# A change to a kernel

A Trainium2 kernel in raw Bass. Each change is traced through the code before it is run; then its result is given, and at the end why.

## The inputs

The reference program's inputs, by name, type and shape:

~~~text
x: float32 [6250, 128]
src: int32 [206250]
dst: int32 [206250]
edge_attr_2: float32 [206250, 2]
edge_attr_5: float32 [206250, 5]
edge_weight: float32 [206250]
L0_gnn_Wk: float32 [128, 128]
L0_gnn_bk: float32 [128]
L0_gnn_Wq: float32 [128, 128]
L0_gnn_bq: float32 [128]
L0_gnn_Wv: float32 [128, 128]
L0_gnn_bv: float32 [128]
L0_gnn_rel_att: float32 [8, 16]
L0_gnn_rel_msg: float32 [8, 16, 16]
L1_gnn_Wm1: float32 [128, 5]
L1_gnn_bm1: float32 [128]
L1_gnn_Wm2: float32 [128, 128]
L1_gnn_bm2: float32 [128]
L1_gnn_Wm3: float32 [128, 128]
L1_gnn_bm3: float32 [128]
L1_gnn_ln_g: float32 [256]
L1_gnn_ln_b: float32 [256]
L1_gnn_Wu1: float32 [214, 256]
L1_gnn_bu1: float32 [214]
L1_gnn_Wu2: float32 [172, 214]
L1_gnn_bu2: float32 [172]
L1_gnn_Wu3: float32 [128, 172]
L1_gnn_bu3: float32 [128]
L2_gnn_W_lin: float32 [128, 128]
L2_gnn_att: float32 [4, 32]
L2_gnn_W_eb: float32 [4, 1]
L2_gnn_bias: float32 [128]
L2_gnn_W_res: float32 [128, 128]
L3_gnn_weight: float32 [128, 4, 32]
L3_gnn_att_weight: float32 [4, 64]
L3_gnn_bias: float32 [128]
~~~

## The kernel

This version passes the check below. Parts that the changes do not touch are left out, as marked.

~~~python
from contextlib import ExitStack
import concourse.bass as bass
from concourse import mybir
ALU = mybir.AluOpType
ACT = mybir.ActivationFunctionType
F32 = mybir.dt.float32
I32 = mybir.dt.int32
BF16 = mybir.dt.bfloat16
AX = mybir.AxisListType
P = 128
N = 6250
E = 206250
D = 128
NB = -(-N // P) + 1
NBX = NB + 2
NP = NB * P
EC = -(-E // P)
EP = EC * P
RUNS = 4
RUN = EC // RUNS
assert RUN * RUNS == EC
ELAST = E - (P - 1) * EC
CH = 6
REC = 8
GROW = CH * REC
U = 4
SLAB = 512
SLABS = -(-(E // CH + 2 * NB + 4 * U) // SLAB)
NCMAX = SLABS * SLAB
LEAD = 3
MX = 6 * CH
# ... lines 32 to 37 left out
BIG = 1.0e30
FLOOR = -1.0e29
RESET = -2.0e29
HUGE = 3.0e38
EPS = 1e-5
U1, U2 = 214, 172
class Tick:
    def __init__(self, sem, by=1):
        self.sem, self.by, self.n = sem, by, 0
# ... lines 47 to 50 left out
def program(nc, dbg, x, src, dst, ea2, ea5, ew, w, out):
    ctx = ExitStack()
    with ctx:
        def sb(name, shape, dt=F32):
            return ctx.enter_context(nc.sbuf_tensor(name, shape, dt))
        def phase(stage, *args):
            with nc.cleanup_on_exit():
                stage(nc, t, s, *args)
        def dram(name, shape, dt=F32):
            return nc.dram_tensor(name, shape, dt, kind="Internal").ap()
# ... lines 61 to 95 left out
def prep(nc, t, s, dst, src, ew, ea2, ea5, x):
    with ExitStack() as ctx:
        def sb(name, shape, dt=F32):
            return ctx.enter_context(nc.sbuf_tensor(name, shape, dt))
        def sem(name):
            return nc.alloc_semaphore(name)
        W = EC + CH - 1
        Q = 52
        NQ = EC // Q
# ... lines 105 to 139 left out
        ps = ctx.enter_context(nc.psum_tensor("ps_prep", [P, 4, 512], F32))
# ... lines 141 to 151 left out
        def overlapped(a, width):
            return bass.AP(tensor=a.tensor, offset=0, ap=[[EC * width, P - 1], [1, W * width]])
        block = ctx.enter_context(nc.Block())
        @block.vector
        def _(v):
# ... lines 157 to 243 left out
        def _(p):
            nc.gpsimd.iota(fi[:], [[1, P]], base=0, channel_multiplier=0, allow_small_or_imprecise_dtypes=True).then_inc(iotas, 1)
            nc.gpsimd.iota(pi[:], [[1, 1]], base=0, channel_multiplier=1, allow_small_or_imprecise_dtypes=True).then_inc(iotas, 1)
            nc.gpsimd.iota(nval[:], [[P, NB]], base=0, channel_multiplier=1, allow_small_or_imprecise_dtypes=True).then_inc(iotas, 1)
            p.wait_ge(dst_out, 16)
            p.wait_ge(vec.sem, at["cii"])
            for b in range(NB):
                if b >= 4:
                    p.wait_ge(vec.sem, at["fine", b - 4])
                nc.gpsimd.indirect_dma_start(out=drow[:, b % 4, :], out_offset=None, in_=t["dstf"],
                                             in_offset=bass.IndirectOffsetOnAxis(ap=cii[:, b:b + 1], axis=0),
                                             ).then_inc(got_row[b % 4], 16)
            p.wait_ge(vec.sem, at["info"])
            p.wait_ge(x_in, 32)
            for b in range(NB):
                nc.gpsimd.indirect_dma_start(out=t["info"], out_offset=bass.IndirectOffsetOnAxis(ap=ranki[:, b:b + 1], axis=0),
                                             in_=info[:, b, :], in_offset=None).then_inc(sorted_out, 16)
        @block.tensor
        def _(pe):
            pe.wait_ge(vec.sem, at["dstr"])
            for r in range(RUNS):
                e = (r + 1) * RUN - 1
                mm = nc.tensor.matmul(ps[:, 0, r * P:(r + 1) * P], dstr[:, e:e + 1].to_broadcast([P, P]), s["ident"][:], start=True, stop=True)
            mat(mm)
            pe.wait_ge(vec.sem, at["ptr"])
            nc.tensor.matmul(ps[:, 1, 0:NB], sh1[:], ptr[:, 0:NB], start=True, stop=False)
            mat(nc.tensor.matmul(ps[:, 1, 0:NB], sh2[:], ptr[:, 1:NB + 1], start=False, stop=True))
            pe.wait_ge(vec.sem, at["cum", NB - 1])
            mat(nc.tensor.matmul(ps[:, 0, 0:P], oneb[:], cum[:, NB, :], start=True, stop=True))
            for g in range(-(-NB // 4)):
                if g >= 2:
                    pe.wait_ge(vec.sem, at["pre", g - 2])
                for j in range(min(4, NB - 4 * g)):
                    b = 4 * g + j
                    nc.tensor.matmul(ps[:, 2 + g % 2, j * P:(j + 1) * P], oneb[:], cum[:, b, :], start=True, stop=False)
                    last = nc.tensor.matmul(ps[:, 2 + g % 2, j * P:(j + 1) * P], ltri[:], oh[:, b, :], start=False, stop=True)
                mat(last)
        @block.scalar
        def _(a):
            a.wait_ge(ld_edge, 16 * 8)
            a.wait_ge(vec.sem, at["reduced"])
            for q in range(NQ):
                if q >= 2:
                    a.wait_ge(rows_out[q % 2], 16 * (q // 2))
                o = rowq[:, q % 2, :, :].rearrange("p e (j c) -> p e j c", c=REC)
                def span(tile, width, c, n):
                    return bass.AP(tensor=tile[:].tensor, offset=q * Q * width + c,
                                   ap=[[W * width, P], [width, Q], [width, CH], [1, n]])
                nc.scalar.activation(o[:, :, :, 0:1], span(srci, 1, 0, 1), ACT.Copy)
                nc.scalar.activation(o[:, :, :, 1:2], span(wgt, 1, 0, 1), ACT.Copy)
                nc.scalar.activation(o[:, :, :, 2:3], span(at2, 2, 0, 1), ACT.Copy)
                nc.scalar.activation(o[:, :, :, 3:8], span(at5, 5, 0, 5), ACT.Copy).then_inc(piece, 1)
        @block.sync
        def _(sp):
            sp.wait_ge(vec.sem, at["pad_dst"])
            sp.dma_start(dsti[0:P - 1, :], bass.AP(tensor=dst.tensor, offset=0, ap=[[EC, P - 1], [1, EC]])).then_inc(ld_dst, 16)
            sp.dma_start(dsti[P - 1:P, 0:ELAST], bass.AP(tensor=dst.tensor, offset=(P - 1) * EC, ap=[[ELAST, 1], [1, ELAST]])).then_inc(ld_dst, 16)
            sp.wait_ge(vec.sem, at["pads"])
            for a, tile, wd in ((src, srci[:], 1), (ew, wgt[:], 1), (ea2, at2[:].rearrange("p a b -> p (a b)"), 2),
                                (ea5, at5[:].rearrange("p a b -> p (a b)"), 5)):
                sp.dma_start(tile[0:P - 1, :], overlapped(a, wd)).then_inc(ld_edge, 16)
                sp.dma_start(tile[P - 1:P, 0:ELAST * wd], bass.AP(tensor=a.tensor, offset=(P - 1) * EC * wd, ap=[[ELAST * wd, 1], [1, ELAST * wd]])).then_inc(ld_edge, 16)
            sp.wait_ge(vec.sem, at["dstr"])
            sp.dma_start(t["dstf"].rearrange("(p r) e -> p (r e)", r=RUNS), dstr[:]).then_inc(dst_out, 16)
            whole = N // P
            sp.dma_start(info[:, 0:whole, 0:D], x[0:whole * P, :].rearrange("(b p) d -> p b d", p=P)).then_inc(x_in, 16)
            sp.dma_start(info[0:N - whole * P, whole, 0:D], x[whole * P:N, :]).then_inc(x_in, 16)
            recs = t["recs"].rearrange("(p e) w -> p e w", p=P)
            for q in range(NQ):
                sp.wait_ge(piece, q + 1)
                sp.dma_start(recs[:, q * Q:(q + 1) * Q, :], rowq[:, q % 2, :, :]).then_inc(rows_out[q % 2], 16)
            sp.wait_ge(sorted_out, 16 * NB)
            back = t["info"].rearrange("(b p) c -> p b c", p=P)
            sp.dma_start(infp[:], back[:, :, D:D + 4]).then_inc(info_in, 16)
            sp.dma_start(s["xp"][:, 0:NB, :], back[:, :, 0:D]).then_inc(info_in, 16)
            sp.wait_ge(info_in, 32)
            sp.wait_ge(rows_out[0], 16 * (-(-NQ // 2)))
            sp.wait_ge(rows_out[1], 16 * (NQ // 2))
def chunk_tables(nc, t, s):
    with ExitStack() as ctx:
        def sb(name, shape, dt=F32):
            return ctx.enter_context(nc.sbuf_tensor(name, shape, dt))
        def sem(name):
            return nc.alloc_semaphore(name)
# ... lines 328 to 338 left out
        after = sb("after", [NB, 1])
# ... lines 340 to 348 left out
        ps = ctx.enter_context(nc.psum_tensor("ps_tab", [P, 6, 512], F32))
# ... lines 350 to 358 left out
        at = {}
        block = ctx.enter_context(nc.Block())
        VS = 9
        @block.vector
# ... lines 363 to 413 left out
        def _(p):
            nc.gpsimd.iota(fi[:], [[1, SLAB]], base=0, channel_multiplier=0, allow_small_or_imprecise_dtypes=True).then_inc(iotas, 1)
            nc.gpsimd.iota(pi[:], [[1, 1]], base=0, channel_multiplier=1, allow_small_or_imprecise_dtypes=True).then_inc(iotas, 1)
            p.wait_ge(vec.sem, at["counts"])
            slabs = p.value_load(s["cnt"][0:1, 1:2], min_val=1, max_val=SLABS)
            p.wait_ge(slab_out, slabs * 32 + 16)
        @block.tensor
        def _(pe):
            mat(nc.tensor.transpose(ps[0:NB, 0, 0:P], s["ptrp"][:], s["ident"][:]))
            mat(nc.tensor.transpose(ps[0:NB, 1, 0:P], s["degp"][:], s["ident"][:]))
            pe.wait_ge(vec.sem, at["first_in"])
            nc.tensor.matmul(ps[0:NB, 2, 0:1], lowtri[:], nch[:], start=True, stop=True)
            mat(nc.tensor.matmul(ps[0:1, 3, 0:1], s["ones"][0:NB, 0:1], nch[:], start=True, stop=True))
            pe.wait_ge(vec.sem, at["counts"])
            slabs = pe.value_load(s["cnt"][0:1, 1:2], min_val=1, max_val=SLABS)
            with pe.Fori(0, slabs) as k:
                pe.wait_ge(slab_hot, k + 1)
                pe.wait_ge(slab_v, k * VS + 2)
                nc.tensor.matmul(ps[:, 0, :], ptrT[:], one[:], start=True, stop=False)
                nc.tensor.matmul(ps[:, 0, :], chs[:], jj[:], start=False, stop=True)
                nc.tensor.matmul(ps[:, 1, :], degT[:], one[:], start=True, stop=False)
                nc.tensor.matmul(ps[:, 1, :], mch[:], jj[:], start=False, stop=True)
                nc.tensor.matmul(ps[:, 2, :], s["ones"][0:NB, :], jj[:], start=True, stop=True)
                nc.tensor.matmul(ps[:, 3, :], pib[:], one[:], start=True, stop=True).then_inc(slab_mat, 1)
        @block.sync
        def _(sp):
            sp.wait_ge(vec.sem, at["counts"])
            sp.dma_start(t["blk"][:, 0:LEAD], lead[:, 0:LEAD]).then_inc(slab_out, 16)
            sp.wait_ge(slab_out, 16)
            slabs = sp.value_load(s["cnt"][0:1, 1:2], min_val=1, max_val=SLABS)
            with sp.Fori(0, slabs) as k:
                to_tab = sp.snap(k * (4 * SLAB))
                to_blk = sp.snap(k * SLAB + LEAD)
                sp.wait_ge(slab_ready, k + 1)
                sp.dma_start(t["tab"][:, bass.ds(to_tab, 4 * SLAB)], tab[:].rearrange("p c w -> p (c w)")).then_inc(slab_out, 16)
                sp.dma_start(t["blk"][:, bass.ds(to_blk, SLAB)], blk[:]).then_inc(slab_out, 16)
def row_stats(nc, v, st6, mv, done, width):
    def step(ins, n):
        ins.then_inc(done, 1)
        v.wait_ge(done, n)
# ... lines 454 to 461 left out
def project_rows(nc, t, s, layer, w):
    with ExitStack() as ctx:
        def sb(name, shape, dt=F32):
            return ctx.enter_context(nc.sbuf_tensor(f"{name}_{layer}", shape, dt))
        def sem(name):
            return nc.alloc_semaphore(f"{name}_{layer}")
# ... lines 468 to 477 left out
        RR = 5
        UN = 2 * RR
# ... lines 480 to 485 left out
        ps_t = ctx.enter_context(nc.psum_tensor(f"ps_t_{layer}", [P, 2, 512], F32))
        ps_r = ctx.enter_context(nc.psum_tensor(f"ps_r_{layer}", [P, 2, 512], F32))
        ps_w = ctx.enter_context(nc.psum_tensor(f"ps_w_{layer}", [P, 512], F32))
# ... lines 489 to 505 left out
        ld_n = [0]
        block = ctx.enter_context(nc.Block())
        @block.sync
        def _(sp):
# ... lines 510 to 512 left out
            def spread(a):
                return bass.AP(tensor=a.tensor, offset=0, ap=[[0, P], [1, D]])
# ... lines 515 to 569 left out
                do(nc.vector.tensor_scalar(rb[:, 0:heads], hmask[:], col[:, 0:1], 0.6, ALU.mult, ALU.mult), "w0")
                v.wait_ge(mat.sem, 1)
                do(nc.vector.tensor_copy(rhs[:, D:D + H2], ps_w[:, 0:H2]), "w1")
            else:
                do(nc.vector.tensor_scalar(rb[:, 0:heads], hmask[:], col[:, 0:1], None, ALU.mult))
                do(nc.vector.tensor_scalar(rb[:, heads:], hmask[:], col[:, 1:2], None, ALU.mult), "w0")
                v.wait_ge(mat.sem, 1)
                do(nc.vector.tensor_copy(rhs[:, D:D + 2 * H2], ps_w[:, 0:2 * H2]), "w1")
            if layer != 0:
                for u in range(RR):
                    do(nc.vector.memset(rows[:, u, 0:V2].rearrange("p (h k) -> p h k", h=H2)[:, :, K2:], 1.0))
            v.wait_ge(var_ok, 1)
            do(nc.vector.reciprocal(rstd[:], rstd[:]))
            def normalise(b, u):
                nc.vector.tensor_scalar(xn[:, u, :], s["xp"][:, bass.ds(b, 1), :].rearrange("p a b -> p (a b)"),
                                        mv[:, bass.ds(b, 1), 0:1].rearrange("p a b -> p (a b)"),
                                        rstd[:, bass.ds(b, 1)], ALU.subtract, ALU.mult).then_inc(xn_ready, 1)
            normalise(0, 0)
            normalise(1, 1)
            v.sem_inc(evacuated, 2)
            v.sem_inc(product, 2)
            with v.Fori(0, NB // UN) as i:
                for u in range(UN):
                    b = i * UN + u
                    m, q = u % 2, u % RR
                    v.wait_ge(turned, b + 1)
                    normalise(b + 2, m)
                    v.wait_ge(product, b + 3)
                    v.wait_ge(row_out[q], i * 32 + (16 if u < RR else 32))
                    r, pr = rows[:, q, :], ps_r[:, m, :]
                    nc.vector.tensor_copy(idx[:, q:q + 1], s["nid"][:, bass.ds(b, 1)])
                    if layer == 0:
                        nc.vector.tensor_tensor(r[:, 0:D + H0], pr[:, 0:D + H0], bias[:, 0:D + H0], ALU.add)
                        nc.vector.tensor_tensor(
                            r[:, D + H0:].rearrange("p (h k) -> p h k", h=H0)[:, :, 0:K0],
                            pr[:, D + H0:2 * D + H0].rearrange("p (h k) -> p h k", h=H0),
                            bias[:, D + H0:2 * D + H0].rearrange("p (h k) -> p h k", h=H0), ALU.add).then_inc(row_ready, 1)
                        nc.vector.tensor_tensor(s["tgt"][:, bass.ds(b, 1), :].rearrange("p a b -> p (a b)"),
                                                pr[:, 2 * D + H0:3 * D + H0], bias[:, 2 * D + H0:], ALU.add).then_inc(evacuated, 1)
                        continue
                    vals = r[:, 0:V2].rearrange("p (h k) -> p h k", h=H2)[:, :, 0:K2]
                    nc.vector.tensor_copy(vals, pr[:, 0:D].rearrange("p (h k) -> p h k", h=H2))
                    if layer == 2:
                        nc.vector.tensor_copy(r[:, V2:], pr[:, D:D + H2]).then_inc(row_ready, 1)
                        nc.vector.tensor_copy(s["tgt"][:, bass.ds(b, 1), :].rearrange("p a b -> p (a b)"), pr[:, 0:D])
                        nc.vector.tensor_copy(s["tsc"][:, bass.ds(b, 1), :].rearrange("p a b -> p (a b)"), pr[:, D:D + H2])
                        nc.vector.tensor_tensor(s["xp"][:, bass.ds(b, 1), :].rearrange("p a b -> p (a b)"),
                                                s["xp"][:, bass.ds(b, 1), :].rearrange("p a b -> p (a b)"),
                                                pr[:, D + H2:cols], ALU.add).then_inc(evacuated, 1)
                    else:
                        nc.vector.tensor_copy(r[:, V2:], pr[:, D + H2:D + 2 * H2]).then_inc(row_ready, 1)
                        nc.vector.tensor_copy(s["tsc"][:, bass.ds(b, 1), :].rearrange("p a b -> p (a b)"),
                                              pr[:, D:D + H2]).then_inc(evacuated, 1)
        @block.scalar
        def _(a):
            a.wait_ge(vec.sem, at["w0"])
            a.wait_ge(stats2, 6)
            nc.scalar.activation(rstd[:], mv[:, :, 1], ACT.Sqrt, bias=s["eps"][:, 0:1]).then_inc(var_ok, 1)
            with a.Fori(0, NB // UN) as i:
                for u in range(UN):
                    m = u % 2
                    a.wait_ge(turned, i * UN + u + 1)
                    a.wait_ge(product, i * UN + u + 1)
                    nc.scalar.activation(hT[:, m, :], ps_t[:, m, 0:P], ACT.Relu).then_inc(h_ready, 1)
        @block.tensor
        def _(pe):
            pe.wait_ge(vec.sem, at["w0"])
            if layer == 0:
                nc.tensor.matmul(ps_w[:, 0:H0], nat[:, 0, :], rb[:, 0:H0], start=True, stop=True)
                nc.tensor.matmul(ps_w[:, H0:D + H0], nat[:, 1, :], mix[:], start=True, stop=True)
                o = D + H0
                nc.tensor.matmul(ps_w[:, o:o + H0], col[:, 1:2].to_broadcast([P, P]), rb[:, 0:H0], start=True, stop=True)
                mat(nc.tensor.matmul(ps_w[:, o + H0:o + H0 + D], col[:, 2:3].to_broadcast([P, P]), mix[:], start=True, stop=True))
            elif layer == 2:
                mat(nc.tensor.matmul(ps_w[:, 0:H2], nat[:, 0, :], rb[:, 0:H2], start=True, stop=True))
            else:
                mat(nc.tensor.matmul(ps_w[:, 0:2 * H2], nat[:, 0, :], rb[:], start=True, stop=True))
            pe.wait_ge(vec.sem, at["w1"])
            def turn(b, u):
                pe.wait_ge(xn_ready, b + 1)
                nc.tensor.transpose(ps_t[:, u, 0:P], xn[:, u, :], s["ident"][:]).then_inc(turned, 1)
            turn(0, 0)
            turn(1, 1)
            with pe.Fori(0, NB // UN) as i:
                for u in range(UN):
                    b = i * UN + u
                    m = u % 2
                    pe.wait_ge(h_ready, b + 1)
                    pe.wait_ge(evacuated, b + 1)
                    nc.tensor.matmul(ps_r[:, m, 0:cols], hT[:, m, :], rhs[:], start=True, stop=True).then_inc(product, 1)
                    turn(b + 2, m)
        @block.gpsimd
        def _(p):
            nc.gpsimd.iota(hp[:], [[-hk, heads]], base=0, channel_multiplier=1, allow_small_or_imprecise_dtypes=True).then_inc(iotas, 1)
            for u in range(RR):
                p.dma_start(credit[:, 4 * u:4 * u + 4], t["info"][0:P, D:D + 4]).then_inc(row_out[u], 16)
            with p.Fori(0, NB // UN) as i:
                for u in range(UN):
                    q = u % RR
                    p.wait_ge(row_ready, i * UN + u + 1)
                    p.sem_inc(passed, 1)
                    nc.gpsimd.indirect_dma_start(out=t[f"row{layer}"], out_offset=bass.IndirectOffsetOnAxis(ap=idx[:, q:q + 1], axis=0),
                                                 in_=rows[:, q, :], in_offset=None).then_inc(row_out[q], 16)
            for q in range(RR):
                p.wait_ge(row_out[q], 16 + 16 * (NB // RR))
def block_numbers(nc, engine, t, i, n, first):
    _, values = nc.values_load_multi_w_load_instructions(
        t["blk"][0:1, bass.ds(i * U + (LEAD + first), n)], engines=(engine,), min_val=0, max_val=NB - 1,
        skip_runtime_bounds_check_because="the table was made on this chip from comparisons with the blocks' first chunks")
    return values
def flat(ap):
    return ap.rearrange("p a b -> p (a b)")
def edges_layer0(nc, t, s, w):
    with ExitStack() as ctx:
        def sb(name, shape, dt=F32):
            return ctx.enter_context(nc.sbuf_tensor(f"{name}_e0", shape, dt))
        def sem(name):
            return nc.alloc_semaphore(f"{name}_e0")
        R = 4
        assert R == U
        assert V0 == ROW2
        HID = CH * P
        tab = sb("tab", [P, R, 4], I32)
        rec = sb("rec", [P, R, GROW])
        meta = sb("meta", [P, R, 2 * CH], I32)
        lk = sb("lim_keep", [P, R, 2])
        vbias = sb("vbias", [P, R, CH])
        xm = sb("xm", [P, R, CH, 6])
        gat = sb("gathered", [P, R, CH + 1, ROW0])
        prod = sb("prod", [P, CH, H0, K0 + 2])
        att = sb("att", [P, CH + 2, H0])
        top = sb("top", [P, H0])
        dif = sb("dif", [P, R, CH + 1, H0])
        exps = sb("exps", [P, R, CH + 1, H0])
        wv = sb("wv", [P, CH + 1, V0])
        io = sb("slot_no", [P, CH])
        xT = sb("xT", [MX, R, P])
        h1 = sb("h1", [P, HID])
        h2 = sb("h2", [P, 2, HID])
        w1x = sb("w1x", [MX, CH, P])
        w2x = sb("w2x", [MX, CH, P])
        w2T = sb("w2T", [P, P])
        w3T = sb("w3T", [P, P])
        w1b = sb("w1b", [MX, P])
        w1n = sb("w1n", [P, CH, 6])
        b2r = sb("b2r", [1, P])
        vrow = sb("vrow", [1, MX])
        smask = sb("smask", [MX, CH])
        sio = sb("sio", [MX, CH])
        b2m = sb("b2m", [MX, P])
        last = s["acc"]
        msg = s["msg"]
        ps_x = ctx.enter_context(nc.psum_tensor("ps_x", [P, 512], F32))
        ps_1 = ctx.enter_context(nc.psum_tensor("ps_1", [P, 1024], F32))
        ps_2 = ctx.enter_context(nc.psum_tensor("ps_2", [P, 1024], F32))
        ps_3 = ctx.enter_context(nc.psum_tensor("ps_3", [P, 512], F32))
        tab_in = [sem(f"tab_in{u}") for u in range(R)]
        rec_in = [sem(f"rec_in{u}") for u in range(R)]
        rows_in = [sem(f"rows_in{u}") for u in range(R)]
        meta_out = [sem(f"meta_out{u}") for u in range(R)]
        passed = sem("passed")
        w_in, iotas, zeroed = sem("w_in"), sem("iotas"), sem("zeroed")
        vec, mat = Tick(sem("w_vec")), Tick(sem("w_mat"))
        idx_ready, valid_ready, masks_ready = sem("idx_ready"), sem("valid_ready"), sem("masks_ready")
        summed, leaky_done = sem("messages_summed"), sem("leaky_done")
        prods, logits, maxed, dif_ready = sem("prods"), sem("logits"), sem("maxed"), sem("dif_ready")
        weighted, acc_ready = sem("weighted"), sem("acc_ready")
        relu2_done, relu1_done, xT_ready, exps_ready, acc_kept = (sem(n) for n in (
            "relu2_done", "relu1_done", "xT_ready", "exps_ready", "acc_kept"))
        m3_done, m2_done, m1_done, x_turned = sem("m3_done"), sem("m2_done"), sem("m1_done"), sem("x_turned")
        at = {}
        block = ctx.enter_context(nc.Block())
        at["w_in"] = 16 * (2 * CH + 5)
        @block.vector
        def _(v):
            def do(ins, key=None):
                n = vec(ins)
                v.wait_ge(vec.sem, n)
                if key:
                    at[key] = n
            for tile in (ps_x, ps_1, ps_2, ps_3, h1, h2, xT, gat, att, top, exps, prod, lk, meta):
                do(nc.vector.memset(tile[:], 0.0))
            do(nc.vector.memset(last[:], 0.0))
            do(nc.vector.memset(msg[:], 0.0))
            do(nc.vector.memset(att[:, CH + 1, :], FLOOR))
            do(nc.vector.memset(w1n[:], 0.0))
            do(nc.vector.memset(vrow[:], 0.0))
            do(nc.vector.memset(vrow[:].rearrange("p (s c) -> p s c", c=6)[:, :, 5:6], 1.0), "cleared")
            v.wait_ge(iotas, 2)
            do(nc.vector.tensor_scalar(smask[:], sio[:], -0.5, None, ALU.is_gt))
            do(nc.vector.scalar_tensor_tensor(smask[:], sio[:], 5.5, smask[:], ALU.is_lt, ALU.mult))
            v.wait_ge(w_in, at["w_in"])
            do(nc.vector.tensor_scalar(w1n[:, 0:1, :].rearrange("p a b -> p (a b)"), w1n[:, 0:1, :].rearrange("p a b -> p (a b)"), 0.01, None, ALU.mult))
            for k in range(1, CH):
                do(nc.vector.tensor_copy(w1n[:, k, :], w1n[:, 0, :]), "w1n")
            for k in range(CH):
                do(nc.vector.tensor_scalar(w1x[:, k, :], w1b[:], smask[:, k:k + 1], None, ALU.mult))
            v.wait_ge(mat.sem, 1)
            do(nc.vector.tensor_copy(b2m[:], ps_3[0:MX, 0:P]))
            do(nc.vector.tensor_tensor(b2m[:], b2m[:], ps_3[0:MX, P:2 * P], ALU.add))
            for k in range(CH):
                do(nc.vector.tensor_scalar(w2x[:, k, :], b2m[:], smask[:, k:k + 1], None, ALU.mult))
            for ring, k in ((prods, 2), (weighted, 3), (m3_done, 1), (x_turned, 3), (relu2_done, 1), (exps_ready, 1),
                            (relu1_done, 1), (acc_kept, 1)):
                v.sem_inc(ring, k)
            at["weights"] = vec.n
            def masks(c, m, sums=None):
                r = rec[:, m, :].rearrange("p (s c) -> p s c", c=REC)
                left = tab[:].bitcast(F32)[:, m, 1:2]
                nc.vector.tensor_copy(meta[:, m, 0:CH], r[:, :, 0]).then_inc(idx_ready, 1)
                nc.vector.tensor_scalar(xm[:, m, :, 5], io[:], left, None, ALU.is_lt).then_inc(valid_ready, 1)
                nc.vector.tensor_copy(meta[:].bitcast(F32)[:, m, CH:2 * CH], r[:, :, 2])
                nc.vector.tensor_scalar(vbias[:, m, :], io[:], left, -BIG, ALU.is_ge, ALU.mult)
                if sums is not None:
                    v.wait_ge(summed, sums)
                nc.vector.tensor_copy(lk[:, m, :], tab[:].bitcast(F32)[:, m, 2:4])
                v.wait_ge(valid_ready, c + 1)
                nc.vector.tensor_tensor(xm[:, m, :, 0:5], r[:, :, 3:8], xm[:, m, :, 5:6].to_broadcast([P, CH, 5]),
                                        ALU.mult).then_inc(masks_ready, 1)
            v.wait_ge(rec_in[0], 16)
            masks(0, 0)
            iters = v.value_load(s["cnt"][0:1, 0:1], min_val=1, max_val=NCMAX // U - 2)
            with v.Fori(0, iters) as i:
                blks = block_numbers(nc, v.engine, t, i, U + 3, -3)
                for u in range(U):
                    c = i * U + u
                    m = (u + 1) % R
                    v.wait_ge(m3_done, c + 1)
                    mt = flat(msg[:, bass.ds(blks[u], 1), :])
                    nc.vector.scalar_tensor_tensor(mt, mt, lk[:, m, 1:2], ps_3[:, 0:P], ALU.mult, ALU.add).then_inc(summed, 1)
                    v.wait_ge(rec_in[m], i * 16 + (16 if u < R - 1 else 32))
                    v.wait_ge(meta_out[m], i * 16 + (16 if u < R - 1 else 32))
                    v.wait_ge(x_turned, c + 1)
                    masks(c + 1, m, c + 1)
                    v.wait_ge(relu2_done, c + 1)
                    hh = h2[:, u % 2, :]
                    nc.vector.scalar_tensor_tensor(hh, ps_2[:, 0:HID], 0.01, hh, ALU.mult, ALU.add).then_inc(leaky_done, 1)
                    v.wait_ge(rows_in[u], i * (16 * CH) + 16 * CH)
                    g = gat[:, u, 1:CH + 1, :]
                    k = g[:, :, 0:D].rearrange("p s (h k) -> p s h k", h=H0)
                    q = flat(s["tgt"][:, bass.ds(blks[u + 3], 1), :]).rearrange("p (h k) -> p h k", h=H0)
                    nc.vector.tensor_tensor(prod[:, :, :, 0:K0], k, q.unsqueeze(1).to_broadcast([P, CH, H0, K0]), ALU.mult)
                    ew = rec[:, u, :].rearrange("p (s c) -> p s c", c=REC)[:, :, 1:2]
                    nc.vector.tensor_tensor(prod[:, :, :, K0], g[:, :, D:D + H0], ew.to_broadcast([P, CH, H0]), ALU.mult)
                    nc.vector.tensor_copy(prod[:, :, :, K0 + 1], vbias[:, u, :].unsqueeze(2).to_broadcast([P, CH, H0])).then_inc(prods, 1)
                    nc.vector.tensor_scalar(att[:, 0, :], top[:], lk[:, u, 0:1], None, ALU.min)
                    v.wait_ge(prods, c + 3)
                    nc.vector.tensor_reduce(att[:, 1:CH + 1, :], prod[:], AX.X, ALU.add).then_inc(logits, 1)
                    v.wait_ge(logits, c + 1)
                    nc.vector.tensor_reduce(top[:], att[:].rearrange("p s h -> p h s"), AX.X, ALU.max).then_inc(maxed, 1)
                    v.wait_ge(maxed, c + 1)
                    nc.vector.tensor_tensor(dif[:, u, :, :], att[:, 0:CH + 1, :],
                                            top[:].unsqueeze(1).to_broadcast([P, CH + 1, H0]), ALU.subtract).then_inc(dif_ready, 1)
                    b = (u - 1) % R
                    v.wait_ge(exps_ready, c + 1)
                    vals = gat[:, b, :, D + H0:].rearrange("p s (h k) -> p s h k", h=H0)
                    nc.vector.tensor_tensor(wv[:].rearrange("p s (h k) -> p s h k", h=H0), vals,
                                            exps[:, b, :, :].unsqueeze(3).to_broadcast([P, CH + 1, H0, K0 + 1]),
                                            ALU.mult).then_inc(weighted, 1)
                    v.wait_ge(weighted, c + 4)
                    nc.vector.tensor_reduce(gat[:, u, 0, D + H0:], wv[:].rearrange("p s f -> p f s"), AX.X,
                                            ALU.add).then_inc(acc_ready, 1)
        @block.scalar
        def _(a):
            a.wait_ge(vec.sem, at["weights"])
            iters = a.value_load(s["cnt"][0:1, 0:1], min_val=1, max_val=NCMAX // U - 2)
            a.wait_ge(x_turned, 4)
            nc.scalar.activation(xT[:, 0, :], ps_x[0:MX, 0:P], ACT.Copy).then_inc(xT_ready, 1)
            with a.Fori(0, iters) as i:
                blks = block_numbers(nc, a.engine, t, i, U, -1)
                for u in range(U):
                    c = i * U + u
                    a.wait_ge(m2_done, c + 1)
                    nc.scalar.activation(h2[:, (u - 1) % 2, :], ps_2[:, 0:HID], ACT.Relu, scale=0.99).then_inc(relu2_done, 1)
                    a.wait_ge(m1_done, c + 1)
                    nc.scalar.activation(h1[:], ps_1[:, 0:HID], ACT.Relu, scale=0.99).then_inc(relu1_done, 1)
                    a.wait_ge(x_turned, c + 5)
                    nc.scalar.activation(xT[:, (u + 1) % R, :], ps_x[0:MX, 0:P], ACT.Copy).then_inc(xT_ready, 1)
                    a.wait_ge(dif_ready, c + 1)
                    nc.scalar.activation(exps[:, u, :, :], dif[:, u, :, :], ACT.Exp).then_inc(exps_ready, 1)
                    a.wait_ge(acc_ready, c + 1)
                    a.wait_ge(acc_kept, c + 1)
                    nc.scalar.activation(flat(last[:, bass.ds(blks[u], 1), :]), gat[:, u, 0, D + H0:], ACT.Copy).then_inc(acc_kept, 1)
        @block.tensor
        def _(pe):
            pe.wait_ge(vec.sem, at["w1n"])
            nc.tensor.matmul(ps_3[0:MX, 0:P], flat(w1n[:]), w2T[:], start=True, stop=True)
            mat(nc.tensor.matmul(ps_3[0:MX, P:2 * P], vrow[:], b2r[:], start=True, stop=True))
            pe.wait_ge(vec.sem, at["weights"])
            iters = pe.value_load(s["cnt"][0:1, 0:1], min_val=1, max_val=NCMAX // U - 2)
            def turn(m):
                nc.tensor.transpose(ps_x[0:MX, 0:P], flat(xm[:, m, :, :]), s["ident"][:]).then_inc(x_turned, 1)
            pe.wait_ge(masks_ready, 1)
            turn(0)
            with pe.Fori(0, iters) as i:
                for u in range(U):
                    c = i * U + u
                    pe.wait_ge(leaky_done, c + 1)
                    for k in range(CH):
                        mm = nc.tensor.matmul(ps_3[:, 0:P], w3T[:], h2[:, u % 2, k * P:(k + 1) * P],
                                              start=(k == 0), stop=(k == CH - 1))
                    mm.then_inc(m3_done, 1)
                    pe.wait_ge(relu1_done, c + 1)
                    xt = xT[:, (u - 1) % R, :]
                    for lo, hi in ((0, 4), (4, CH)):
                        nc.tensor.matmul(ps_2[:, lo * P:hi * P], w2T[:], h1[:, lo * P:hi * P], start=True, stop=False)
                        for k in range(lo, hi):
                            mm = nc.tensor.matmul(ps_2[:, k * P:(k + 1) * P], w2x[:, k, :], xt, start=False, stop=(k == hi - 1))
                    mm.then_inc(m2_done, 1)
                    pe.wait_ge(xT_ready, c + 1)
                    for k in range(CH):
                        mm = nc.tensor.matmul(ps_1[:, k * P:(k + 1) * P], w1x[:, k, :], xT[:, u, :], start=True, stop=True)
                    mm.then_inc(m1_done, 1)
                    turn((u + 1) % R)
        @block.gpsimd
        def _(p):
            nc.gpsimd.iota(io[:], [[1, CH]], base=0, channel_multiplier=0, allow_small_or_imprecise_dtypes=True).then_inc(iotas, 1)
            nc.gpsimd.iota(sio[:], [[-6, CH]], base=0, channel_multiplier=1, allow_small_or_imprecise_dtypes=True).then_inc(iotas, 1)
            def records(m):
                nc.gpsimd.indirect_dma_start(out=rec[:, m, :], out_offset=None, in_=t["recs"],
                                             in_offset=bass.IndirectOffsetOnAxis(ap=tab[:, m, 0:1], axis=0)).then_inc(rec_in[m], 16)
            iters = p.value_load(s["cnt"][0:1, 0:1], min_val=1, max_val=NCMAX // U - 2)
            p.wait_ge(vec.sem, at["cleared"])
            for m in range(2):
                p.wait_ge(tab_in[m], 16)
                records(m)
            with p.Fori(0, iters) as i:
                for u in range(U):
                    c = i * U + u
                    m = (u + 2) % R
                    p.wait_ge(tab_in[m], i * 16 + (16 if u < R - 2 else 32))
                    p.wait_ge(prods, c + 1)
                    p.sem_inc(passed, 1)
                    records(m)
                    p.wait_ge(idx_ready, c + 1)
                    p.wait_ge(weighted, c + 1)
                    p.sem_inc(passed, 1)
                    for k in range(CH):
                        nc.gpsimd.indirect_dma_start(out=gat[:, u, 1 + k, :], out_offset=None, in_=t["row0"],
                                                     in_offset=bass.IndirectOffsetOnAxis(ap=meta[:, u, k:k + 1], axis=0)).then_inc(rows_in[u], 16)
            for u in range(R):
                p.wait_ge(rec_in[u], iters * 16 + (16 if u < 2 else 0))
                p.wait_ge(tab_in[u], iters * 16 + 16)
                p.wait_ge(meta_out[u], iters * 16 + (32 if u <= 1 else 16))
            p.sem_inc(passed, 1)
        @block.sync
        def _(sp):
            n = 0
            sp.wait_ge(vec.sem, at["cleared"])
            for tile, a in ([(w1b[6 * k:6 * k + 5, :], w["L1_gnn_Wm1T"]) for k in range(CH)]
                            + [(w1b[6 * k + 5:6 * k + 6, :], w["L1_gnn_bm1"].rearrange("(a n) -> a n", a=1)) for k in range(CH)]
                            + [(w1n[:, 0, 0:5], w["L1_gnn_Wm1"]), (w1n[:, 0, 5:6], w["L1_gnn_bm1"].rearrange("(n a) -> n a", a=1)),
                               (w2T[:], w["L1_gnn_Wm2T"]), (w3T[:], w["L1_gnn_Wm3T"]),
                               (b2r[:], w["L1_gnn_bm2"].rearrange("(a n) -> a n", a=1))]):
                sp.dma_start(tile, a).then_inc(w_in, 16)
                n += 16
            assert n == at["w_in"]
            for m in range(R):
                sp.dma_start(t["meta"][NCMAX - 1], meta[:, m, :]).then_inc(meta_out[m], 16)
                sp.wait_ge(meta_out[m], 16)
                sp.dma_start(tab[:, m, :], t["tab"][:, 4 * m:4 * m + 4]).then_inc(tab_in[m], 16)
            iters = sp.value_load(s["cnt"][0:1, 0:1], min_val=1, max_val=NCMAX // U - 2)
            sp.wait_ge(masks_ready, 1)
            sp.dma_start(t["meta"][0], meta[:, 0, :]).then_inc(meta_out[0], 16)
            with sp.Fori(0, iters) as i:
                for u in range(U):
                    c = i * U + u
                    m = (u + 1) % R
                    ahead = sp.snap(c * 4 + 4 * U)
                    mine = sp.snap(c + 1)
                    sp.wait_ge(masks_ready, c + 2)
                    sp.dma_start(t["meta"][bass.ds(mine, 1)].rearrange("a p w -> p (a w)"), meta[:, m, :]).then_inc(meta_out[m], 16)
                    sp.dma_start(tab[:, u, :], t["tab"][:, bass.ds(ahead, 4)]).then_inc(tab_in[u], 16)
            behind = sp.snap(iters * U + 1)
            sp.wait_ge(summed, iters * U)
            sp.dma_start(t["meta"][bass.ds(behind, U - 1)].rearrange("a p w -> p a w"), meta[:, 1:U, :]).then_inc(meta_out[1], 16)
def node_mlp(nc, t, s, w):
    with ExitStack() as ctx:
        def sb(name, shape, dt=F32):
            return ctx.enter_context(nc.sbuf_tensor(f"{name}_n1", shape, dt))
        def sem(name):
            return nc.alloc_semaphore(f"{name}_n1")
        def psum(name, width):
            return ctx.enter_context(nc.psum_tensor(f"{name}_n1", [P, width], F32))
        G = 2
        STEPS = NB // G
        GP = G * P
        M1 = (P, U1 - P)
        M2 = (P, U2 - P)
        h, ag = s["tgt"], s["msg"]
        rden = sb("rden", [P, NB, H0])
        st6 = sb("st6", [P, 2, NB, 6])
        mv = sb("mv", [P, 2, NB, 2])
        rstd = sb("rstd", [P, NB])
        mean = sb("mean", [P, NB])
        half = sb("half_difference", [P, NB])
        stage = sb("msg_block", [P, 2, P])
        bm3 = sb("bm3", [P, D])
        bu3 = sb("bu3", [P, D])
        w1n = sb("wu1_natural", [P, 2, U1])
        w1 = sb("wu1", [P, 2, U1])
        w2 = sb("wu2", [P, 2, U2])
        w3 = sb("wu3", [P, 2, D])
        g = sb("ln_g", [P, 2])
        b = sb("ln_b", [P, 2])
        b1 = sb("b1", [P, 2])
        b2 = sb("b2", [P, 2])
        xn = sb("cat_norm", [P, G, 2, P])
        catT = sb("catT", [P, 2, GP])
        z1 = sb("z1", [P, 2, GP])
        z2 = sb("z2", [P, 2, GP])
        u1 = sb("u1", [P, 2, GP])
        u2 = sb("u2", [P, 2, GP])
        ps_t, ps_1, ps_2, ps_3, ps_m = psum("ps_t", 512), psum("ps_1", 512), psum("ps_2", 512), psum("ps_3", 512), psum("ps_m", 1024)
        ld = sem("w_in")
        vec, mat, sq = Tick(sem("vec")), Tick(sem("mat")), Tick(sem("sqrts"))
        row1, row2, row3 = sem("row1"), sem("row2"), sem("row3")
        bn1, bn2, normed, staged, turned, summed = (sem(n) for n in ("bn1", "bn2", "normed", "staged", "turned", "summed"))
        xn_ready, cat_turned, cat_ready = sem("xn_ready"), sem("cat_turned"), sem("cat_ready")
        z1_mm, z1_ready, u1_ready = sem("z1_mm"), sem("z1_ready"), sem("u1_ready")
        z2_mm, z2_ready, u2_ready = sem("z2_mm"), sem("z2_ready"), sem("u2_ready")
        out_mm, x_ready = sem("out_mm"), sem("x_ready")
        at = {}
        block = ctx.enter_context(nc.Block())
        def spread(a):
            return bass.AP(tensor=a.tensor, offset=0, ap=[[0, P], [1, D]])
        def column(a, o, n):
            return a.rearrange("(d a) -> d a", a=1)[o:o + n, :]
        loads = [(bm3[:], spread(w["L1_gnn_bm3"])), (bu3[:], spread(w["L1_gnn_bu3"]))]
        for k in range(2):
            lo = k * P
            loads += [(w1n[:, k, :], w["L1_gnn_Wu1T"][lo:lo + P, :]), (g[:, k:k + 1], column(w["L1_gnn_ln_g"], lo, P)),
                      (b[:, k:k + 1], column(w["L1_gnn_ln_b"], lo, P)),
                      (w2[0:M1[k], k, :], w["L1_gnn_Wu2T"][lo:lo + M1[k], :]),
                      (w3[0:M2[k], k, :], w["L1_gnn_Wu3T"][lo:lo + M2[k], :]),
                      (b1[0:M1[k], k:k + 1], column(w["L1_gnn_bu1"], lo, M1[k])),
                      (b2[0:M2[k], k:k + 1], column(w["L1_gnn_bu2"], lo, M2[k]))]
        def each_step(engine, step):
            for j in range(-1, 2):
                step(j)
            with engine.Fori(2, STEPS - 2) as j:
                step(j)
            for j in range(STEPS - 2, STEPS + 2):
                step(j)
        def has(j):
            return not isinstance(j, int) or 0 <= j < STEPS
        @block.sync
        def _(sp):
            for o, i in loads:
                sp.dma_start(o, i).then_inc(ld, 16)
        @block.vector
        def _(v):
            def do(ins, key=None):
                n = vec(ins)
                v.wait_ge(vec.sem, n)
                if key:
                    at[key] = n
            acc = s["acc"][:].rearrange("p b (h k) -> p b h k", h=H0)
            xs = s["xp"][:, 0:NB, :]
            do(nc.vector.tensor_scalar(rden[:], acc[:, :, :, K0], 1e-30, None, ALU.max))
            do(nc.vector.reciprocal(rden[:], rden[:]))
            do(nc.vector.tensor_tensor(acc[:, :, :, 0:K0], acc[:, :, :, 0:K0], rden[:].unsqueeze(3).to_broadcast([P, NB, H0, K0]), ALU.mult))
            xh = xs.rearrange("p b (h k) -> p b h k", h=H0)
            do(nc.vector.scalar_tensor_tensor(xh, acc[:, :, :, 0:K0], 0.0, xh, ALU.max, ALU.add))
            with v.Fori(0, NB // 10) as i:
                for u in range(10):
                    k = i * 10 + u
                    nc.vector.bn_stats(flat(st6[:, 0, bass.ds(k, 1), :]), flat(s["xp"][:, bass.ds(k, 1), :])).then_inc(bn1, 1)
            v.wait_ge(bn1, NB)
# ... lines 1039 to 1050 left out
            with v.Fori(0, NB // 10) as i:
                for u in range(10):
                    n, k = i * 10 + u, u % 2
                    v.wait_ge(turned, n + 3)
                    nc.vector.scalar_tensor_tensor(flat(ag[:, bass.ds(n, 1), :]), bm3[:], s["degp"][:, bass.ds(n, 1)],
                                                   ps_m[:, 512 * k:512 * k + P], ALU.mult, ALU.add).then_inc(summed, 1)
            v.wait_ge(summed, NB + 2)
            with v.Fori(0, NB // 10) as i:
                for u in range(10):
# ... lines 1060 to 1087 left out
            def step(j):
                if has(j - 2):
                    v.wait_ge(out_mm, j - 1)
                    for q in range(G):
                        n = (j - 2) * G + q
                        xb = flat(s["xp"][:, bass.ds(n, 1), :])
                        nc.vector.tensor_tensor(xb, xb, ps_3[:, q * P:(q + 1) * P], ALU.add).then_inc(x_ready, 1)
                if has(j - 1):
                    v.wait_ge(z2_ready, j)
# ... lines 1097 to 1111 left out
        def _(a):
# ... lines 1113 to 1123 left out
            def step(j):
                if has(j - 1):
                    a.wait_ge(z2_mm, j)
                    for k in range(2):
                        ins = nc.scalar.activation(z2[0:M2[k], k, :], ps_2[0:M2[k], k * GP:(k + 1) * GP], ACT.Identity, bias=b2[0:M2[k], k:k + 1])
                    ins.then_inc(z2_ready, 1)
                if has(j):
# ... lines 1131 to 1139 left out
        def _(pe):
            pe.sem_inc(summed, 2)
            with pe.Fori(0, NB // 10) as i:
                for u in range(10):
                    n, k = i * 10 + u, u % 2
                    pe.wait_ge(staged, n + 1)
                    pe.wait_ge(summed, n + 1)
                    nc.tensor.transpose(ps_m[:, 512 * k:512 * k + P], stage[:, k, :], s["ident"][:]).then_inc(turned, 1)
            pe.wait_ge(ld, 16 * len(loads))
            for m in range(2):
                for k in range(2):
                    mm = nc.tensor.matmul(ps_t[0:M1[m], m:m + 1], w1n[:, k, m * P:m * P + M1[m]], b[:, k:k + 1], start=(k == 0), stop=(k == 1))
            mat(mm)
            pe.wait_ge(vec.sem, at["b1"])
            def step(j):
                if has(j - 2):
                    pe.wait_ge(u2_ready, j - 1)
                    for q in range(G):
                        for k in range(2):
                            mm = nc.tensor.matmul(ps_3[:, q * P:(q + 1) * P], u2[0:M2[k], k, q * P:(q + 1) * P], w3[0:M2[k], k, :],
                                                  start=(k == 0), stop=(k == 1))
                    mm.then_inc(out_mm, 1)
                if has(j - 1):
                    pe.wait_ge(u1_ready, j)
                    for m in range(2):
                        for k in range(2):
                            mm = nc.tensor.matmul(ps_2[0:M2[m], m * GP:(m + 1) * GP], w2[0:M1[k], k, m * P:m * P + M2[m]], u1[0:M1[k], k, :],
                                                  start=(k == 0), stop=(k == 1))
                    mm.then_inc(z2_mm, 1)
                if has(j):
                    pe.wait_ge(cat_ready, j + 1)
                    for m in range(2):
                        for k in range(2):
                            mm = nc.tensor.matmul(ps_1[0:M1[m], m * GP:(m + 1) * GP], w1[:, k, m * P:m * P + M1[m]], catT[:, k, :],
                                                  start=(k == 0), stop=(k == 1))
                    mm.then_inc(z1_mm, 1)
                if has(j + 1):
                    pe.wait_ge(xn_ready, j + 2)
                    for q in range(G):
                        for k in range(2):
                            o = k * GP + q * P
                            mm = nc.tensor.transpose(ps_t[:, o:o + P], xn[:, q, k, :], s["ident"][:])
                    mm.then_inc(cat_turned, 1)
            each_step(pe, step)
def edge_attention(nc, t, s, layer, w, out):
    with ExitStack() as ctx:
        def sb(name, shape, dt=F32):
            return ctx.enter_context(nc.sbuf_tensor(f"{name}_e{layer}", shape, dt))
        def sem(name):
            return nc.alloc_semaphore(f"{name}_e{layer}")
        R = U
# ... lines 1191 to 1220 left out
        ps = ctx.enter_context(nc.psum_tensor(f"ps_e{layer}", [P, 512], F32))
        scattered, loop_abs, loop_exps = sem("scattered"), sem("loop_abs"), sem("loop_exps")
        at = {}
        block = ctx.enter_context(nc.Block())
        def spread(a, n):
            return bass.AP(tensor=a.tensor, offset=0, ap=[[0, P], [1, n]])
# ... lines 1227 to 1328 left out
        def _(a):
            if layer == 2:
                nc.scalar.activation(big[:], s["tgt"][:], ACT.Abs).then_inc(loop_abs, 1)
            a.wait_ge(vec.sem, at["start"])
            iters = a.value_load(s["cnt"][0:1, 0:1], min_val=1, max_val=NCMAX // U - 2)
            with a.Fori(0, iters) as i:
                blks = block_numbers(nc, a.engine, t, i, U, -1)
                for u in range(U):
                    c = i * U + u
                    if layer == 2:
                        a.wait_ge(z_ready, c + 1)
                        nc.scalar.activation(az[:], z[:], ACT.Abs).then_inc(abs_ready, 1)
                    a.wait_ge(slots_summed, c + 1)
                    nc.scalar.activation(gat[:, u, 0, 0:V2], ps[:, 0:V2], ACT.Copy).then_inc(acc_ready, 1)
                    a.wait_ge(acc_ready, c + 2)
                    a.wait_ge(acc_kept, c + 1)
                    nc.scalar.activation(flat(s["acc"][:, bass.ds(blks[u], 1), :]), gat[:, u, 0, :], ACT.Copy).then_inc(acc_kept, 1)
                    a.wait_ge(dif_ready, c + 1)
                    nc.scalar.activation(exps[:], dif[:], ACT.Exp).then_inc(exps_ready, 1)
            if layer == 2:
                a.wait_ge(vec.sem, at["merged"])
                nc.scalar.activation(e_sum[:], e_sum[:], ACT.Exp).then_inc(loop_exps, 1)
                nc.scalar.activation(e_loop[:], e_loop[:], ACT.Exp).then_inc(loop_exps, 1)
        @block.tensor
        def _(pe):
            pe.wait_ge(vec.sem, at["start"])
            iters = pe.value_load(s["cnt"][0:1, 0:1], min_val=1, max_val=NCMAX // U - 2)
            with pe.Fori(0, iters) as i:
                for u in range(U):
                    pe.wait_ge(weighted, i * U + u + 4)
                    for k in range(CH + 1):
                        mm = nc.tensor.matmul(ps[:, 0:V2], s["ident"][:], wv[:, k, :], start=(k == 0), stop=(k == CH))
                    mm.then_inc(slots_summed, 1)
        @block.gpsimd
        def _(p):
            nc.gpsimd.iota(io[:], [[1, CH]], base=0, channel_multiplier=0, allow_small_or_imprecise_dtypes=True).then_inc(iotas, 1)
            iters = p.value_load(s["cnt"][0:1, 0:1], min_val=1, max_val=NCMAX // U - 2)
            p.wait_ge(vec.sem, at["start"])
            with p.Fori(0, iters) as i:
                for u in range(U):
                    c = i * U + u
                    p.wait_ge(meta_in[u], i * 16 + 16)
                    p.wait_ge(weighted, c + 1)
                    p.sem_inc(passed, 1)
                    for k in range(CH):
                        nc.gpsimd.indirect_dma_start(out=gat[:, u, 1 + k, :], out_offset=None, in_=t[f"row{layer}"],
                                                     in_offset=bass.IndirectOffsetOnAxis(ap=meta[:, u, k:k + 1], axis=0)).then_inc(rows_in[u], 16)
            for u in range(R):
                p.wait_ge(tab_in[u], iters * 16 + 16)
                p.wait_ge(meta_in[u], iters * 16 + 16)
            p.sem_inc(passed, 1)
            if layer == 3:
                p.wait_ge(vec.sem, at["x"])
                for b in range(-(-N // P)):
                    n = min(P, N - b * P)
                    nc.gpsimd.indirect_dma_start(out=out, out_offset=bass.IndirectOffsetOnAxis(ap=s["nid"][0:n, b:b + 1], axis=0),
                                                 in_=s["xp"][0:n, b, :], in_offset=None).then_inc(scattered, 16)
                p.wait_ge(scattered, 16 * (-(-N // P)))
        @block.sync
        def _(sp):
            for o, i in loads:
                sp.dma_start(o, i).then_inc(w_in, 16)
            for u in range(R):
                sp.dma_start(tab[:, u, :], t["tab"][:, 4 * u:4 * u + 4]).then_inc(tab_in[u], 16)
                sp.dma_start(meta[:, u, :], t["meta"][u]).then_inc(meta_in[u], 16)
            iters = sp.value_load(s["cnt"][0:1, 0:1], min_val=1, max_val=NCMAX // U - 2)
            with sp.Fori(0, iters) as i:
                for u in range(U):
                    c = i * U + u
                    ahead = sp.snap(c * 4 + 4 * U)
                    mahead = sp.snap(c + U)
                    sp.wait_ge(logits, c * 2 + 2)
                    sp.dma_start(tab[:, u, :], t["tab"][:, bass.ds(ahead, 4)]).then_inc(tab_in[u], 16)
                    sp.dma_start(meta[:, u, :], t["meta"][bass.ds(mahead, 1)].rearrange("a p w -> p (a w)")).then_inc(meta_in[u], 16)
EDGES = ("x", "src", "dst", "edge_attr_2", "edge_attr_5", "edge_weight")
WEIGHTS = ("L0_gnn_Wk", "L0_gnn_bk", "L0_gnn_Wq", "L0_gnn_bq", "L0_gnn_Wv", "L0_gnn_bv", "L0_gnn_rel_att", "L0_gnn_rel_msg",
# ... lines 1405 to 1408 left out
TURNED = ("L0_gnn_Wk", "L0_gnn_Wq", "L1_gnn_Wm1", "L1_gnn_Wm2", "L1_gnn_Wm3", "L1_gnn_Wu1", "L1_gnn_Wu2", "L1_gnn_Wu3",
          "L2_gnn_W_lin", "L2_gnn_W_res")
def kernel(**inputs):
# ... lines 1412 to 1420 left out
    aps = {name: nc.dram_tensor(f"in_{name}", a.shape, _mybir.dt.from_np(a.dtype), kind="ExternalInput").ap()
           for name, a in arrays.items()}
    out = nc.dram_tensor("out_x", [N, D], F32, kind="ExternalOutput").ap()
# ... lines 1424 to 1428 left out
~~~

## The check

Each version is built for the chip and then run in the instruction-level simulator with its race detector on. The run must end, and the outputs must be finite and agree with the reference within bounds. A version can fail by a data race, a semaphore race, a deadlock, NaN or inf, wrong values, a read of memory that it has not written, or a refusal by the build. The simulator fills memory that was never written with NaN and refuses most reads of bytes that still belong to an earlier tile.

## Change 1, to the kernel above

~~~diff
--- before.py
+++ after.py
@@ -722,7 +722,7 @@
         ps_x = ctx.enter_context(nc.psum_tensor("ps_x", [P, 512], F32))
         ps_1 = ctx.enter_context(nc.psum_tensor("ps_1", [P, 1024], F32))
         ps_2 = ctx.enter_context(nc.psum_tensor("ps_2", [P, 1024], F32))
-        ps_3 = ctx.enter_context(nc.psum_tensor("ps_3", [P, 512], F32))
+        ps_3 = ctx.enter_context(nc.psum_tensor("ps_3", [P, 1024], F32))
         tab_in = [sem(f"tab_in{u}") for u in range(R)]
         rec_in = [sem(f"rec_in{u}") for u in range(R)]
         rows_in = [sem(f"rows_in{u}") for u in range(R)]
@@ -794,16 +794,16 @@
                 for u in range(U):
                     c = i * U + u
                     m = (u + 1) % R
+                    v.wait_ge(relu2_done, c + 1)
+                    hh = h2[:, u % 2, :]
+                    nc.vector.scalar_tensor_tensor(hh, ps_2[:, 0:HID], 0.01, hh, ALU.mult, ALU.add).then_inc(leaky_done, 1)
                     v.wait_ge(m3_done, c + 1)
                     mt = flat(msg[:, bass.ds(blks[u], 1), :])
-                    nc.vector.scalar_tensor_tensor(mt, mt, lk[:, m, 1:2], ps_3[:, 0:P], ALU.mult, ALU.add).then_inc(summed, 1)
+                    nc.vector.scalar_tensor_tensor(mt, mt, lk[:, m, 1:2], ps_3[:, 512 * ((u + 1) % 2):512 * ((u + 1) % 2) + P], ALU.mult, ALU.add).then_inc(summed, 1)
                     v.wait_ge(rec_in[m], i * 16 + (16 if u < R - 1 else 32))
                     v.wait_ge(meta_out[m], i * 16 + (16 if u < R - 1 else 32))
                     v.wait_ge(x_turned, c + 1)
                     masks(c + 1, m, c + 1)
-                    v.wait_ge(relu2_done, c + 1)
-                    hh = h2[:, u % 2, :]
-                    nc.vector.scalar_tensor_tensor(hh, ps_2[:, 0:HID], 0.01, hh, ALU.mult, ALU.add).then_inc(leaky_done, 1)
                     v.wait_ge(rows_in[u], i * (16 * CH) + 16 * CH)
                     g = gat[:, u, 1:CH + 1, :]
                     k = g[:, :, 0:D].rearrange("p s (h k) -> p s h k", h=H0)
@@ -865,8 +865,9 @@
                 for u in range(U):
                     c = i * U + u
                     pe.wait_ge(leaky_done, c + 1)
+                    o3 = 512 * (u % 2)
                     for k in range(CH):
-                        mm = nc.tensor.matmul(ps_3[:, 0:P], w3T[:], h2[:, u % 2, k * P:(k + 1) * P],
+                        mm = nc.tensor.matmul(ps_3[:, o3:o3 + P], w3T[:], h2[:, u % 2, k * P:(k + 1) * P],
                                               start=(k == 0), stop=(k == CH - 1))
                     mm.then_inc(m3_done, 1)
                     pe.wait_ge(relu1_done, c + 1)
@@ -876,6 +877,7 @@
                         for k in range(lo, hi):
                             mm = nc.tensor.matmul(ps_2[:, k * P:(k + 1) * P], w2x[:, k, :], xt, start=False, stop=(k == hi - 1))
                     mm.then_inc(m2_done, 1)
+                    pe.wait_ge(masks_ready, c + 2)
                     pe.wait_ge(xT_ready, c + 1)
                     for k in range(CH):
                         mm = nc.tensor.matmul(ps_1[:, k * P:(k + 1) * P], w1x[:, k, :], xT[:, u, :], start=True, stop=True)
~~~

### Trace

1. Hunks in order.
   - `ps_3` grows from [P, 512] to [P, 1024] F32, two banks.
   - On vector, the leaky op (`relu2_done`, `h2`, `ps_2`, `leaky_done`) moves to the head of the trip, ahead of the msg op.
   - The msg op reads `ps_3` at `512*((u+1)%2)`.
   - PE writes the third product at `o3 = 512*(u%2)`.
   - PE gains `pe.wait_ge(masks_ready, c + 2)` before the `ps_1` matmuls and the turn.

2. Space. `ps_x` 1 bank, `ps_1` 2, `ps_2` 2, `ps_3` 2: 7 of 8. The program lines are left out; the printed phases open their own PSUM inside an ExitStack. Each m3 output is 128 fp32 columns starting at a bank boundary, so it stays in one bank. The msg op has one PSUM tensor input, which is legal for VectorE.

3. Does the reader pick the right half? `v.sem_inc(m3_done, 1)` seeds 1, so PE trip c raises it to c+2. Vector trip c waits c+1, meaning PE trip c-1, which wrote half (c-1)%2 = (u+1)%2.
   - c=0: half 1, zeroed by the memset of `ps_3[:]`.
   - c=1: half 0, from PE trip 0.
   - c=4 (u=0): half 1, from PE trip 3 (u=3, half 1).

   U=4 is even, so parity carries over the loop edge. On trip 0 the old code read leftover setup products from columns 0:P; now zeros are read for the leading dummy chunk, so those bytes are written and finite.

4. Can PE overwrite a half still being read? PE trip c writes half c%2, last read by vector trip c-1. PE waits `leaky_done` c+1. Before that leaky was issued, vector trip c-1 passed `v.wait_ge(summed, sums)` with sums = c inside `masks`, so its msg op had completed. During PE m3 of trip c, the vector msg op of trip c may run, but on the other half: a different bank, hence no collision under the Trainium skill's PSUM page. Setup reads of half 0 into `b2m` were waited through `do` before the loop.

5. The pairing of data. Vector trip c reads m3 of c-1, whose `h2` came from scalar trip c-2, which read m2 of PE trip c-2, made from chunk c-3. `blks[u]` starts at -3 and `lk[:, (u+1)%4]` still holds chunk c-3, since `masks` overwrites it only after `summed`. The move leaves that intact. A repeated `mt` block is covered by the same `summed` wait.

6. Leaky in its new place. It waits `relu2_done` c+1: seed 1 plus scalar trips 0 to c-1. Scalar c-1 wrote `h2[(c-2)%2]` = `h2[u%2]` and waited `m2_done` c, so `ps_2` is complete too. PE replaces `ps_2` only after `leaky_done` c+1. Scalar trip c writes the other `h2` half after `m2_done` c+1, which follows PE's m3 of c-1.

7. What did `leaky_done` formerly prove that PE needs? That `masks(c+1)` had been issued before, for `turn((u+1)%R)` reading `xm`. Counts: `masks(0)` gives 1, so `masks(c+1)` gives c+2, exactly the added wait. Column 5 is covered as well: the last masks op follows `valid_ready`. PE's m1 uses `xT[u]` under `xT_ready` c+1 and `ps_1` under `relu1_done` c+1; `ps_x` reuse is also under `xT_ready` c+1. None used leaky.

8. Does the new wait close a cycle? Trip 0: leaky passes on seed 1; PE runs m3 (m3_done 2) and m2 (m2_done 1), then waits `masks_ready` 2. Vector passes `m3_done` 1, `rec_in[1]` 16, `meta_out[1]` 16 and `x_turned` 1 on seed 3, then posts 2. Middle c: `masks(c+1)` needs m3 of c-1, turn c-3 (x_turned c+1), and records issued at gpsimd trip c-1 after `prods` c; all are earlier work. Scalar c needs m2 of PE trip c, posted before the new wait. `exps_ready` c+1 comes from scalar c-1, which needs turn c-1 and thus `masks(c)`. The last trip has the same shape; nothing after the loop waits for more.

9. Vector neighbours. Without leaky between, `masks(c+1)` is followed by the `prod` ops, which read slot u, written one trip earlier behind completed waits, not slot m. Leaky now follows the `gat` reduce and shares no bytes with it. Does m3_done running ahead matter? A wait for c+1 with c+2 posted still implies m3 of c-1, as MATMULs complete in order per the Trainium skill's TensorE page. `tab` and `meta` traffic still hangs on `masks_ready`.

10. Weighing: no fault appears. The riskiest access is the `turn` read of `xm` after the reorder, closed by `pe.wait_ge(masks_ready, c + 2)`; next is the reuse of `ps_3` halves, closed by the `summed` wait in `masks`. The forecast is a pass.

Verdict before the run: it passes the check (chance of passing: 93 in 100).

### Result

The version passed the check.

## Why change 1 passed

A near version failed with a data race:

~~~text
PsumBankConflict: PSUM bank conflict (core 0): PE WRITE(ps_3) and the earlier DVE READ(ps_3) both use PSUM bank 5, partitions 0-31, and nothing orders them: the earlier instruction is DVE instruction #759 and engine PE is only synchronized with DVE instructions through #758.
[cut]
~~~

From that version to this one:

~~~diff
--- before.py
+++ after.py
@@ -723,5 +723,5 @@
         ps_1 = ctx.enter_context(nc.psum_tensor("ps_1", [P, 1024], F32))
         ps_2 = ctx.enter_context(nc.psum_tensor("ps_2", [P, 1024], F32))
-        ps_3 = ctx.enter_context(nc.psum_tensor("ps_3", [P, 512], F32))
+        ps_3 = ctx.enter_context(nc.psum_tensor("ps_3", [P, 1024], F32))
         tab_in = [sem(f"tab_in{u}") for u in range(R)]
         rec_in = [sem(f"rec_in{u}") for u in range(R)]
@@ -800,5 +800,5 @@
                     v.wait_ge(m3_done, c + 1)
                     mt = flat(msg[:, bass.ds(blks[u], 1), :])
-                    nc.vector.scalar_tensor_tensor(mt, mt, lk[:, m, 1:2], ps_3[:, 0:P], ALU.mult, ALU.add).then_inc(summed, 1)
+                    nc.vector.scalar_tensor_tensor(mt, mt, lk[:, m, 1:2], ps_3[:, 512 * ((u + 1) % 2):512 * ((u + 1) % 2) + P], ALU.mult, ALU.add).then_inc(summed, 1)
                     v.wait_ge(rec_in[m], i * 16 + (16 if u < R - 1 else 32))
                     v.wait_ge(meta_out[m], i * 16 + (16 if u < R - 1 else 32))
@@ -866,6 +866,7 @@
                     c = i * U + u
                     pe.wait_ge(leaky_done, c + 1)
+                    o3 = 512 * (u % 2)
                     for k in range(CH):
-                        mm = nc.tensor.matmul(ps_3[:, 0:P], w3T[:], h2[:, u % 2, k * P:(k + 1) * P],
+                        mm = nc.tensor.matmul(ps_3[:, o3:o3 + P], w3T[:], h2[:, u % 2, k * P:(k + 1) * P],
                                               start=(k == 0), stop=(k == CH - 1))
                     mm.then_inc(m3_done, 1)
@@ -877,9 +878,9 @@
                             mm = nc.tensor.matmul(ps_2[:, k * P:(k + 1) * P], w2x[:, k, :], xt, start=False, stop=(k == hi - 1))
                     mm.then_inc(m2_done, 1)
+                    pe.wait_ge(masks_ready, c + 2)
                     pe.wait_ge(xT_ready, c + 1)
                     for k in range(CH):
                         mm = nc.tensor.matmul(ps_1[:, k * P:(k + 1) * P], w1x[:, k, :], xT[:, u, :], start=True, stop=True)
                     mm.then_inc(m1_done, 1)
-                    pe.wait_ge(masks_ready, c + 2)
                     turn((u + 1) % R)
         @block.gpsimd
~~~

The change puts the leaky op ahead of the msg op, so `leaky_done` no longer shows that the vector engine has read `ps_3` in the same trip. PE trip c starts its third product after `pe.wait_ge(leaky_done, c + 1)`, while vector trip c may still be reading the product of PE trip c-1.

The near version has that order with one bank, `ps_3[:, 0:P]`, on both sides. Its message says PE is synchronized with DVE only through #758 and that #759 reads `ps_3` in bank 5. Likely #758 is the leaky op and #759 the msg op.

Here PE writes at `o3 = 512 * (u % 2)` and the msg op reads at `512 * ((u + 1) % 2)`. These are different 2 KiB banks, and U=4 keeps the parity over the loop edge. The half that PE trip c overwrites was read in vector trip c-1. `v.wait_ge(summed, sums)` with sums = c, inside `masks`, completes that read before the leaky op of trip c is issued.

The rule is in the message and the PSUM page: two engines need an order on one bank and quadrant. In the kernel before the change, leaky came after the msg op and the `summed` wait, so `leaky_done` protected the single bank.

On a chip. No chip run of this version is shown, and a pass in the simulator leaves that open.

The trace in hindsight. The forecast was right. Step 4 decided it: the concurrent read and write use different halves, and reuse of a half is closed by the `summed` wait with sums = c. The near run shows that one bank fails with these waits; its `masks_ready` wait also stands elsewhere, but it comes after the third product in both versions, so it does not bear on this fault.

Recounted and correct: `m3_done` at c+2 after PE trip c, `masks_ready` at c+2 after `masks(c+1)`, `x_turned` c+1 for the turn of chunk c-3, and 7 of 8 banks.

Step 10 ranks the `xm` read first; the near version's fault was in the `ps_3` reuse it ranks second. The clean run settles for the simulator the step 8 doubt about a cycle. Step 2 leaves other PSUM holders in unprinted `program` lines open, and the build accepted the space.

To carry over. When a signalling op moves ahead of a neighbour on its engine, list what its semaphore used to prove about that neighbour. Where a PSUM bank's reuse rested on it, check that the write and read are ordered in another way, or that they now fall in different banks or quadrants and each one's next write is ordered behind the read, as by a completed wait.
